# A change to a kernel

A Trainium2 kernel in raw Bass. Each change is traced through the code before it is run; then its result is given, and at the end why.

## The inputs

From the reference program:

~~~python
kernel_name = 'mk_early_fusion_d4_tok_img768_r4_2c52f2'
~~~

The reference program's inputs, by name, type and shape:

~~~text
x: float32 [16, 3, 84, 84]
txt: float32 [16, 77, 192]
L0_tok_conv_w: float32 [192, 3, 16, 16]
L0_tok_conv_b: float32 [192]
L0_tok_pos_table: float32 [1024, 192]
L0_attn_W_qkv: float32 [576, 192]
L0_attn_b_qkv: float32 [576]
L0_ffn_ln1_g: float32 [192]
L0_ffn_ln1_b: float32 [192]
L0_ffn_qkv_w: float32 [192, 576]
L0_ffn_qkv_b: float32 [576]
L0_ffn_proj_w: float32 [192, 192]
L0_ffn_proj_b: float32 [192]
L0_ffn_ln2_g: float32 [192]
L0_ffn_ln2_b: float32 [192]
L0_ffn_gate_w: float32 [192, 8]
L0_ffn_w1: float32 [8, 192, 768]
L0_ffn_b1: float32 [8, 768]
L0_ffn_w2: float32 [8, 768, 192]
L0_ffn_b2: float32 [8, 192]
L1_attn_qkv_w: float32 [576, 192]
L1_attn_qkv_b: float32 [576]
L1_attn_ln_g: float32 [192]
L1_attn_ln_b: float32 [192]
L1_ffn_ln_gamma: float32 [192]
L1_ffn_ln_beta: float32 [192]
L1_ffn_router_w: float32 [192, 8]
L1_ffn_w1: float32 [8, 192, 768]
L1_ffn_w2: float32 [8, 768, 192]
L2_attn_W_q_lin: float32 [192, 192]
L2_attn_b_q_lin: float32 [192]
L2_attn_W_k_lin: float32 [192, 192]
L2_attn_b_k_lin: float32 [192]
L2_attn_W_v_lin: float32 [192, 192]
L2_attn_b_v_lin: float32 [192]
L2_attn_W_q_loc: float32 [192, 192]
L2_attn_b_q_loc: float32 [192]
L2_attn_W_k_loc: float32 [192, 192]
L2_attn_b_k_loc: float32 [192]
L2_attn_W_v_loc: float32 [192, 192]
L2_attn_b_v_loc: float32 [192]
L2_attn_W_out: float32 [192, 192]
L2_attn_b_out: float32 [192]
L2_attn_W_g1: float32 [576, 192]
L2_attn_b_g1: float32 [192]
L2_attn_W_g2: float32 [192, 192]
L2_attn_b_g2: float32 [192]
L2_attn_gamma1: float32 [192]
L2_attn_beta1: float32 [192]
L2_ffn_P: float32 [8, 192, 16]
L2_ffn_C: float32 [8, 64, 16]
L2_ffn_W1: float32 [8, 64, 16, 32]
L2_ffn_b1: float32 [8, 64, 32]
L2_ffn_W2: float32 [8, 64, 32, 16]
L2_ffn_b2: float32 [8, 64, 16]
L2_ffn_G1: float32 [128, 64]
L2_ffn_g1b: float32 [64]
L2_ffn_G2: float32 [64, 192]
L2_ffn_g2b: float32 [192]
L3_attn_w_attn: float32 [192, 576]
L3_attn_w_proj: float32 [192, 192]
L3_attn_b_proj: float32 [192]
L3_ffn_gate_weight: float32 [16, 192]
L3_ffn_Wg: float32 [16, 768, 192]
L3_ffn_Wu: float32 [16, 768, 192]
L3_ffn_Wd: float32 [16, 192, 768]
L3_ffn_Ws_g: float32 [384, 192]
L3_ffn_Ws_u: float32 [384, 192]
L3_ffn_Ws_d: float32 [192, 384]
~~~

## The kernel

This version passes the check below. Parts that the changes do not touch are left out, as marked.

~~~python
import math
from contextlib import ExitStack
import concourse.bass as bass
from concourse import mybir
B = 16
L = 102
NP = 25
D = 192
C = 2
K = D // C
H = 12
HD = D // H
# ... lines 13 to 15 left out
T = B * L
CONV_K = 6
GB = 4
G = B // GB
# ... lines 20 to 22 left out
E01 = 8
F = 768
FM = F // 128
NS = 8
# ... lines 27 to 43 left out
TILES = (2 * T + E01 * 127) // 128
# ... lines 45 to 51 left out
PACKS = {
# ... lines 53 to 67 left out
    "l0r": [("g", K, C), ("b", K, C), ("gate", K, C * E01), ("wide_g", 128, 2), ("wide_b", 128, 2)],
    "l1r": [("g", K, C), ("b", K, C), ("gate", K, C * E01), ("wide_g", 128, 2), ("wide_b", 128, 2)],
# ... lines 70 to 90 left out
    def __init__(self, eng, sem, before=0):
        self.eng, self.sem, self.before, self.n = eng, sem, before, 0
    def done(self, ins):
        ins.then_inc(self.sem, 1)
        self.n += 1
    def wait(self):
        self.eng.wait_ge(self.sem, self.before + self.n)
SEM_BANK = 72
def fill(pe, g, bank, n):
    halves = g["pack_const"][:, 0:256].bitcast(BF16)
    for _ in range(n):
        pe.matmul(bank, halves[:, 0:128], halves[:, :], start=True, stop=True)
# ... lines 103 to 105 left out
        self.bank = g["sem_banks"][g["phases"] % 2]
# ... lines 107 to 110 left out
        for sem in self.used:
# ... lines 112 to 114 left out
    def sb(self, name, shape, dt=F32):
        return self.stack.enter_context(self.nc.sbuf_tensor(f"{self.phase}_{name}", shape, dt))
    def sem(self, name):
        handle = self.nc.alloc_semaphore(f"{self.phase}_{name}", self.bank[len(self.used)])
        self.used.append(handle)
        return handle
# ... lines 121 to 133 left out
        ps = g["ps"]
# ... lines 135 to 180 left out
class Norm:
    def __init__(self, m, g, name, twice=False):
# ... lines 183 to 185 left out
        self.moments = m.sb(name + "_moments", [L, 2, 2])
        self.shifted = m.sb(name + "_shifted", [L, times, 2])
        self.rstd = m.sb(name + "_rstd", [L, times, 2])
# ... lines 189 to 191 left out
    def begin(self, dve, steps, src):
# ... lines 193 to 196 left out
        for j in range(2):
            steps.done(dve.bn_aggr(self.moments[:, j, :], self.stats[:, j, :]))
        steps.wait()
        last = dve.tensor_scalar(self.shifted[:, 0, :], self.moments[:, :, 1], EPS, None, ALU.add)
        if self.twice:
            last = dve.tensor_scalar(self.shifted[:, 1, :], self.moments[:, :, 1], 1.0 + EPS, EPS * EPS, ALU.mult, ALU.add)
        last.then_inc(self.var_ready, 1)
    def apply(self, dve, i, src, dst, time=0):
        dve.wait_ge(self.rstd_ready, i + 1)
        return [dve.tensor_scalar(dst[j], src[j], self.moments[:, j, 0:1], self.rstd[:, time, j:j + 1],
                                  ALU.subtract, ALU.mult) for j in range(2)]
    def pool(self, pool, i):
        pool.wait_ge(self.var_ready, i + 1)
        pool.tensor_tensor(self.rstd[:, :, :], self.shifted[:, :, :], self.neg_half, ALU.pow).then_inc(self.rstd_ready, 1)
def retention(nc, g, dram):
# ... lines 212 to 214 left out
    ps, h = g["ps"], g["h"]
    with ExitStack() as stack:
        m = Memory(nc, g, stack, "ret")
        stats = m.sb("stats", [L, GB, 6])
        moments = m.sb("moments", [L, 2, GB, 2])
        shifted = m.sb("shifted", [L, GB])
        rstd = m.sb("rstd", [L, GB])
# ... lines 222 to 244 left out
        def _(pe):
# ... lines 246 to 291 left out
            fill(pe, g, ps[:, 0, 0, :], 12)
# ... lines 293 to 329 left out
        def _(pool):
            for q in range(G):
                pool.wait_ge(var_ready, q + 1)
                pool.tensor_tensor(rstd[:, :], shifted[:, :], g["const"].at("neg_half16")[:, 0:GB], ALU.pow)\
                    .then_inc(rstd_ready, 1)
        @block.vector
        def _(dve):
            steps = Batch(dve, dve_steps)
            def normalise(q):
# ... lines 339 to 341 left out
                for b in range(GB):
                    steps.done(dve.bn_aggr(moments[:, q % 2, b, :], stats[:, b, :]))
                steps.wait()
                dve.tensor_scalar(shifted[:, :], moments[:, q % 2, :, 1], EPS, None, ALU.add).then_inc(var_ready, 1)
                dve.wait_ge(rstd_ready, q + 1)
                for b in range(GB):
                    dve.tensor_scalar(z[:, q % 2, b, :], h[:, GB * q + b, :], moments[:, q % 2, b, 0:1],
                                      rstd[:, b:b + 1], ALU.subtract, ALU.mult).then_inc(z_ready, 1)
# ... lines 350 to 357 left out
            def decayed(q):
                dve.wait_ge(s_ps, q + 1)
                dve.tensor_tensor(sT[:, :, :], pair_bank(2, L)[:, 0:NG].rearrange("p (b n) -> p b n", b=GB),
                                  w.at("decay").unsqueeze(1).broadcast_to([L, GB, L]), ALU.mult).then_inc(s_ready, 1)
# ... lines 362 to 373 left out
def softmax_attention(nc, g, phase, residual, mask=None, conv=False, project=True, dram=None, experts=None,
# ... lines 375 to 378 left out
    ps, h, x = g["ps"], g["h"], g.get("x")
    two_norms = residual != "plain"
    keep = residual == "keep"
    ahead = 3
    earlier = g["earlier_moves"][experts] if experts else 0
    back = [g["rows_z"], x] if experts else []
    freed = 2
    with ExitStack() as stack:
        m = Memory(nc, g, stack, phase)
        norm = Norm(m, g, "norm", two_norms)
# ... lines 389 to 454 left out
        def _(pe):
# ... lines 456 to 528 left out
            fill(pe, g, ps[:, 0, 0, :], 60 if experts else 12)
# ... lines 530 to 544 left out
            with pe.Fori(0, B // 4) as two:
                for u in range(2):
                    i = 2 * two + u
                    for j in range(2):
# ... lines 549 to 552 left out
                        fill(pe, g, ps[:, j, 0, :], 2)
# ... lines 554 to 565 left out
        def _(act):
            def xT_copies(n, side):
                act.wait_ge(xT_ps, n + 1)
                if two_norms:
# ... lines 570 to 579 left out
            def copies(dst, bias, side):
                for t in range(HT):
# ... lines 582 to 584 left out
                    elif t == 0:
                        act.activation(dst[:, 0:2, :, :].rearrange("p t j n -> p (t j n)"), two_blocks(side), ACT.Copy)
                    elif t == 2:
# ... lines 588 to 628 left out
            with act.Fori(0, B // 4) as two:
                for u in range(2):
                    i = 2 * two + u
                    for j in range(2):
# ... lines 633 to 640 left out
                        elif conv:
# ... lines 642 to 688 left out
        def _(dve):
# ... lines 690 to 700 left out
            def add_rows_back(n, steps):
                dve.wait_ge(rows_back, n + 1)
                for k in range(2):
                    if k:
                        steps.wait()
                    for tile in pair(n):
                        steps.done(dve.scalar_tensor_tensor(h[:, tile, :], back[k][:, tile, :], g["share"][:, k, tile],
                                                            h[:, tile, :], ALU.mult, ALU.add))
# ... lines 709 to 713 left out
            def end(n, par, steps):
                rows = [h[:, tile, :] for tile in pair(n)]
                for ins in norm.apply(dve, n, rows, [z[:, par, j:j + 1, :] for j in range(2)], int(two_norms)):
# ... lines 717 to 743 left out
            def mix(n, par, a, steps):
# ... lines 745 to 749 left out
                steps.done(dve.tensor_scalar(dst, raw, own_w, None, ALU.mult))
                steps.wait()
                dve.scalar_tensor_tensor(dst[:, :, 1:L], raw[:, :, 0:L - 1], side_w, dst[:, :, 1:L], ALU.mult, ALU.add)\
                   .then_inc(left_added, 1)
                dve.wait_ge(left_added, 2 * n + a + 1)
                dve.scalar_tensor_tensor(dst[:, :, 0:L - 1], raw[:, :, 1:L], side_w, dst[:, :, 0:L - 1], ALU.mult, ALU.add)\
                   .then_inc(mixed, 1)
            def below_maximum(n, j):
# ... lines 758 to 762 left out
                for a in range(2):
                    dve.wait_ge(top_ready, 4 * n + 2 * j + a + 1)
                    dve.tensor_tensor(p[:, j, groups(a), :, :], banked(j)[:, groups(a), :, :],
                                      peaks[:, groups(a), :].unsqueeze(3).broadcast_to([L, 2, HT, L]), ALU.subtract)\
                       .then_inc(below_ready, 1)
            def divide(i, j, steps):
# ... lines 769 to 774 left out
                dve.tensor_tensor(into.rearrange("p (r t n) -> p t r n", r=RG, t=HT), heads[:, :, :, 0:HD],
                                  sums.unsqueeze(3).broadcast_to([L, HT, RG, HD]), ALU.mult).then_inc(o_ready, 1)
# ... lines 777 to 818 left out
            with dve.Fori(0, B // 4) as two:
                for u in range(2):
# ... lines 821 to 823 left out
                    for j in range(2):
                        below_maximum(i + j, 1 - j)
                        divide(i, j, steps)
                        if j == (0 if two_norms else 1):
# ... lines 828 to 842 left out
        self.eng, self.sem, self.n = eng, sem, 0
    def done(self, ins):
        ins.then_inc(self.sem, 1)
        self.n += 1
    def wait(self):
        self.eng.wait_ge(self.sem, self.n)
# ... lines 849 to 860 left out
def fusion_and_gates(nc, g, dram):
    w, wf = g["l2a"], g["l2f"]
    ident = g["const"].at("ident")
    ps, h, xT, o = g["ps"], g["h"], g["xT_all"], g["o_all"]
    with ExitStack() as stack:
# ... lines 866 to 880 left out
        moments = m.sb("moments", [L, B, 2])
        shifted = m.sb("shifted", [L, B])
        rstd = m.sb("rstd", [L, B])
# ... lines 884 to 887 left out
        kept = m.sb("kept", [L, B, NS, 8])
# ... lines 889 to 915 left out
        z_stored = [m.sem(f"z_stored{a}") for a in range(2)]
# ... lines 917 to 923 left out
        def pair_at(side, bank, n, width=D):
# ... lines 925 to 927 left out
        def four(q):
            return slice(q * GB, (q + 1) * GB)
# ... lines 930 to 938 left out
        def split(n):
            return n // GB % 2 == 0
        def split_before(n):
            return sum(split(k) for k in range(n))
# ... lines 943 to 946 left out
        def _(sp):
# ... lines 948 to 950 left out
            for c in range(G):
                there = four(c)
                sp.wait_ge(z2_ready, GB * (c + 1))
                sp.wait_ge(z3_ready, GB * (c + 1))
                for n, (p, q) in enumerate(PAIRS):
                    sp.dma_start(g["z_pairs"][:, n * NR:(n + 1) * NR, there, :].rearrange("s k b l -> s k (b l)"),
                                 z_parts[:, c % 2, q - 1, :, :]).then_inc(z_stored[c % 2], 16)
# ... lines 958 to 969 left out
                if c == 1:
                    for a in range(2):
                        sp.wait_ge(z_stored[a], 16 * len(PAIRS))
# ... lines 973 to 978 left out
            for a in range(2):
                sp.wait_ge(z_stored[a], 16 * len(PAIRS) * (G // 2))
# ... lines 981 to 985 left out
        def _(pool):
            pool.memset(lin_v[:, :, D:D + 1], 1.0).then_inc(ones_ready, 1)
            for t in range(B + 2):
                c, e = t // GB, t - 2
                if t % GB == 0 and c < G:
                    pool.wait_ge(var_ready, c + 1)
                    pool.tensor_tensor(rstd[:, four(c)], shifted[:, four(c)], g["const"].at("neg_half16")[:, 0:GB],
                                       ALU.pow).then_inc(rstd_ready, 1)
                n = t - 1
                if 0 <= n < B:
# ... lines 996 to 998 left out
                    pool.tensor_tensor(expo[:, :, :], score[:, n % 2, :, 0:NM], kept[:, n, :, 0:1].broadcast_to([L, NS, NM]),
                                       ALU.subtract).then_inc(below_ready, 1)
                if t < B:
                    pool.wait_ge(z2_ready, t + 1)
                    pool.tensor_tensor(z_parts[:, c % 2, 2, t % GB, :], z_left[:, :], z_parts[:, c % 2, 1, t % GB, :],
                                       ALU.subtract).then_inc(z3_ready, 1)
                if e >= 0 and split(e):
                    pool.wait_ge(g2_ready, split_before(e + 1))
                    pool.tensor_tensor(g_parts[:, e // GB // 2, 2, :, e % GB, :], g_left[:, :, :],
                                       g_parts[:, e // GB // 2, 1, :, e % GB, :], ALU.subtract).then_inc(g3_ready, 1)
        @block.tensor
        def _(pe):
# ... lines 1011 to 1042 left out
            def mix_transposes(q):
# ... lines 1044 to 1046 left out
                for n in range(2 * C):
                    if n >= 2:
                        if n == 2 and q + 1 < G:
                            pe.wait_ge(lin_x_ready, 4 * (q + 2))
                        fill(pe, g, ps[:, 1, 0, :], 4 if n == 2 else 2)
# ... lines 1052 to 1072 left out
            def fused_transposes(q):
                pe.wait_ge(gate_in, q + 1)
                fill(pe, g, ps[:, 0, 0, :], 10)
# ... lines 1076 to 1112 left out
            def step(t):
                biased, shared = (t - 6) // GB if t % GB == 2 else -1, (t - 8) // GB if t % GB == 0 else -1
                if 0 <= t < B:
                    if t % GB == 0:
                        if t // GB + 2 < G:
                            pe.wait_ge(lin_x_ready, 4 * (t // GB + 2) + 2)
                        fill(pe, g, ps[:, 1, 1, :], 10)
# ... lines 1120 to 1144 left out
                if t > B - GB:
                    fill(pe, g, ps[:, 1, 1, :], 4)
# ... lines 1147 to 1187 left out
        def _(act):
# ... lines 1189 to 1228 left out
            def step(t):
# ... lines 1230 to 1243 left out
                if 0 <= t < B:
# ... lines 1245 to 1248 left out
                    if t >= 2 * GB and t % GB == 0:
                        act.wait_ge(z_stored[t // GB % 2], 16 * len(PAIRS) * (t // GB // 2))
# ... lines 1251 to 1262 left out
                if 0 <= n < B:
                    act.wait_ge(gT_ps, n + 1)
                    if split(n):
# ... lines 1266 to 1273 left out
                if 0 <= n < B and split(n):
# ... lines 1275 to 1298 left out
        def _(dve):
# ... lines 1300 to 1317 left out
            def lin_results(q):
# ... lines 1319 to 1328 left out
                for n in range(2):
                    last = dve.tensor_tensor(lin_o[:, 2 * n:2 * n + 2, :], pair_at(1, 1, n),
                                             lin_d[:, 2 * n:2 * n + 2].unsqueeze(2).broadcast_to([L, 2, D]), ALU.mult)
                last.then_inc(lin_o_ready, 1)
            def differences(q):
# ... lines 1334 to 1336 left out
                steps.done(dve.tensor_tensor(diff[:, :, :], lin_o[:, :, :], o[:, four(q), :], ALU.subtract))
            def based(q):
                steps.done(dve.tensor_tensor(h[:, four(q), :], h[:, four(q), :],
# ... lines 1340 to 1348 left out
            def fuse(q):
                dve.wait_ge(gate_open, q + 1)
                steps.wait()
                steps.done(dve.tensor_tensor(diff[:, :, :], diff[:, :, :], gate[:, :, :], ALU.mult))
                steps.wait()
                dve.tensor_tensor(gate[:, :, :], diff[:, :, :], o[:, four(q), :], ALU.add).then_inc(fused_ready, 1)
# ... lines 1355 to 1361 left out
            def spread_of(c):
# ... lines 1363 to 1366 left out
                for b in range(c * GB, (c + 1) * GB):
                    steps.done(dve.bn_aggr(moments[:, b, :], stats[:, b, :]))
                steps.wait()
                dve.tensor_scalar(shifted[:, four(c)], moments[:, four(c), 1], EPS, None, ALU.add).then_inc(var_ready, 1)
            def normed(n):
# ... lines 1372 to 1374 left out
                dve.tensor_scalar(z[:, n % GB, :], h[:, n, :], moments[:, n, 0:1], rstd[:, n:n + 1],
                                  ALU.subtract, ALU.mult).then_inc(z_ready, 1)
            def step(t):
# ... lines 1378 to 1380 left out
                if 0 <= n < B:
# ... lines 1382 to 1387 left out
                    dve.tensor_copy(kept[:, n, :, 0:KEEP], best[:, :, 0:KEEP]).then_inc(best_ready, 1)
                if 0 <= t < B:
# ... lines 1390 to 1393 left out
                    dve.tensor_tensor(z_left[:, :], sT_bank, z_parts[:, t // GB % 2, 0, t % GB, :], ALU.subtract)\
                       .then_inc(z1_left, 1)
                if 0 <= n < B:
# ... lines 1397 to 1399 left out
                    for k in range(NS):
                        last = dve.match_replace(marked[:, k, :], kept[:, n, k, :], score[:, n % 2, k, :], MARK)
                    steps.done(last)
                if 0 <= n < B:
# ... lines 1404 to 1407 left out
                    dve.scalar_tensor_tensor(chosen[:, n % 2, :, :], marked[:, :, 0:NM], MARK, expo[:, :, :],
                                             ALU.is_ge, ALU.mult).then_inc(chosen_ready, 1)
                e = t - 2
                if 0 <= e < B and split(e):
# ... lines 1412 to 1415 left out
                    dve.tensor_tensor(g_left[:, :, :], gT_split, g_parts[:, e // GB // 2, 0, :, e % GB, :], ALU.subtract)\
                       .then_inc(g1_left, 1)
                c = (t - 4) // GB
                if t % GB == 0 and 0 <= c < G:
                    mine = kept[:, four(c), :, :].rearrange("p b s k -> p (b s) k")
                    if c:
                        steps.wait()
                    dve.tensor_tensor(few[:, :, :], mine[:, :, 0:KEEP], mine[:, :, 0:1].broadcast_to([L, GB * NS, KEEP]),
                                      ALU.subtract).then_inc(few_ready, 1)
# ... lines 1425 to 1440 left out
            steps.done(dve.memset(kept[:, :, :, KEEP:8], NEVER))
# ... lines 1442 to 1484 left out
def routed_experts(nc, g, dram, phase, pack, func, two_norms, sub_parts=False):
    w, const = g[pack], g["const"]
    ident, iota = const.at("ident"), const.at("iota")
    bias = "b2" in g["down_fields"][phase]
    ps, h, x = g["ps"], g["h"], g["x"]
    xs, ys = g["xs"], g["ys"]
    width = g["down_width"][phase]
    NE = B * E01
    with ExitStack() as stack:
        m = Memory(nc, g, stack, phase)
        neg_half = const.at("neg_half16")
        norms = 1 + two_norms
        stats = m.sb("stats", [L, B, 6])
        moments = m.sb("moments", [L, B, 2])
        shifted = m.sb("shifted", [L, norms, B])
        rstd = m.sb("rstd", [L, norms, B])
        z = g["rows_z"]
        xT = m.sb("xT", [K, C, B * L])
        logits = m.sb("logits", [L, B, E01])
        best = m.sb("best", [L, B, 8])
        place = m.sb("place", [L, B, 8], U32)
        placef = m.sb("placef", [L, B, 2])
        gap = m.sb("gap", [L, B])
# ... lines 1508 to 1513 stand in the diff
        held = m.sb("held", [L, E01])
        enough = m.sb("enough", [L, E01, 13])
        tiles_of = [m.sb(f"tiles_of{n}", [L, 4 + E01]) for n in range(2)]
        rank = m.sb("rank", [L, B, E01])
        where = m.sb("where", [L, B, 2, E01])
        slotf = m.sb("slotf", [L, B, 2])
        slot = g["slot"]
        split = m.sb("split", [L, 2, B * 2], U32)
        splitf = m.sb("splitf", [L, 2, B * 2])
        named = m.sb("named", [L, B * 2, 2, TILES], BF16)
        token_sums = m.sb("token_sums", [128, 2 * TILES])
        tokens = m.sb("tokens", [128, TILES], U32)
        passed = m.sb("passed", [1, TILES, E01])
        ownerf = m.sb("ownerf", [1, TILES])
        owner = m.sb("owner", [1, TILES], mybir.dt.int32)
        up = m.sb("up", [128, 3, F + F // 2])
        down = m.sb("down", [128, E01, width])
        xt = m.sb("xt", [128, 3, 2 * WIDE])
# ... lines 1532 to 1540 stand in the diff
        z_ready, xT_ps, xT_ready = m.sem("z_ready"), m.sem("xT_ps"), m.sem("xT_ready")
        logits_ps, gap_ready, ratio_ready = m.sem("logits_ps"), m.sem("gap_ready"), m.sem("ratio_ready")
        both_ready, count_ps, slot_ready = m.sem("both_ready"), m.sem("count_ps"), m.sem("slot_ready")
# ... lines 1544 to 1551 stand in the diff
        xtT_ps, xtT_ready = m.sem("xtT_ps"), m.sem("xtT_ready")
        hid_ps, hid_ready, y_ps, y_ready = m.sem("hid_ps"), m.sem("hid_ready"), m.sem("y_ps"), m.sem("y_ready")
        stored = [m.sem(f"stored{j}") for j in range(2)]
        if sub_parts:
            raw_loaded, part_steps = m.sem("raw_loaded"), m.sem("part_steps")
            raw = g["pack_l0f"][:, 0:NM * 32]
            parts = sub_up_parts(g)
        block = stack.enter_context(nc.Block())
        def down_at(expert, name):
            start, cols = g["down_fields"][phase][name]
            return down[:, ds(expert, 1), start:start + cols].squeeze(1)
        def expert_of(eng, i):
            return eng.value_load(owner[0:1, i:i + 1], min_val=0, max_val=E01 - 1)
        def four(q):
            return slice(q * GB, (q + 1) * GB)
# ... lines 1567 to 1573 stand in the diff
            return ps[:, 0, 2 * (i % 2) + half, 0:3 * 128]
        def y_bank(i):
            return ps[:, 1, 2 + i % 2, 0:D]
        @block.sync
        def _(sp):
            def load_up(i):
                if i >= 3:
                    sp.wait_ge(hid_ps, 2 * (i - 2))
                sp.dma_start(up[:, i % 3, :],
                             dram[phase + "_up"][ds(expert_of(sp, i), 1)].rearrange("e p n -> p (e n)"))\
                  .then_inc(up_loaded[i % 3], 16)
            def store(i):
                sp.wait_ge(y_ready, i + 1)
                sp.dma_start(ys[i * 128:(i + 1) * 128, :], y[:, i % 2, :]).then_inc(stored[i % 2], 16)
            for e in range(E01):
                sp.dma_start(down[:, e, :], dram[phase + "_down"][e]).then_inc(down_loaded, 16)
            if sub_parts:
                sp.dma_start(raw, dram["sub_up"]).then_inc(raw_loaded, 16)
            sp.wait_ge(z_ready, B)
            rows = xs.rearrange("(b t) d -> t b d", b=B)
            sp.dma_start(rows[:, :, 0:D], z[:, 0:B, :]).then_inc(z_stored, 16)
            sp.dma_start(rows[:, :, D:2 * WIDE], z[:, 0:B, WIDE:D]).then_inc(z_stored, 16)
            sp.wait_ge(owner_ready, 1)
            for i in range(3):
                load_up(i)
            for i in range(TILES):
                if i + 3 < TILES:
# ... lines 1601 to 1603 left out
            store(TILES - 1)
            if sub_parts:
                sp.wait_ge(part_steps, 20)
            for j in range(2):
                sp.wait_ge(stored[j], 16 * ((TILES + 1 - j) // 2))
        @block.gpsimd
        def _(pool):
            for q in range(G):
                pool.wait_ge(var_ready, q + 1)
                pool.tensor_tensor(rstd[:, :, four(q)], shifted[:, :, four(q)],
                                   neg_half[:, 0:norms * GB].rearrange("p (a n) -> p a n", a=norms), ALU.pow)\
                    .then_inc(rstd_ready, 1)
            pool.wait_ge(z_stored, 32)
            pool.wait_ge(tokens_ready, 1)
            def split_quarter(n):
# ... lines 1619 to 1621 left out
                elif n >= 4:
# ... lines 1623 to 1626 left out
                else:
                    pool.tensor_tensor(raw[:, quarter], raw[:, quarter], part, ALU.subtract).then_inc(part_steps, 1)
            for i in range(TILES):
# ... lines 1630 to 1637 left out
        def _(pe):
# ... lines 1639 to 1645 left out
            def up_products(i):
                pe.wait_ge(xtT_ready, i + 1)
                pe.wait_ge(up_loaded[i % 3], 16 * (i // 3 + 1))
                if i >= 2:
                    pe.wait_ge(hid_ready, 2 * (i - 1))
                for half in range(2):
                    for t in range(3):
                        n = 3 * half + t
                        pe.matmul(hid_bank(i, half)[:, t * 128:(t + 1) * 128], up[:, i % 3, n * 128:(n + 1) * 128],
                                  xtT[:, i % 2, 0, :], start=(t == 0), stop=False, skip_group_check=True)
                for t in range(3):
                    for half in range(2):
                        rows = slice(REST * half, REST * (half + 1))
                        last = pe.matmul(hid_bank(i, half)[:, t * 128:(t + 1) * 128],
                                         up[rows, i % 3, F + t * 128:F + (t + 1) * 128], xtT[rows, i % 2, 1, :],
                                         start=False, stop=(t == 2), tile_position=(REST * half, 0), skip_group_check=True)
                        if t == 2:
                            last.then_inc(hid_ps, 1)
            def down_products(i, expert):
                pe.wait_ge(hid_ready, 2 * (i + 1))
                if i >= 2:
                    pe.wait_ge(y_ready, i - 1)
                wd = down_at(expert, "w")
                for t in range(FM):
# ... lines 1670 to 1676 stand in the diff
                for b in range(GB):
                    pe.wait_ge(z_ready, q * GB + b + 1)
                    for c in range(C):
                        last = pe.transpose(z_bank(q, c)[:, b * L:(b + 1) * L], z[:, q * GB + b, c * K:(c + 1) * K],
                                            ident[0:L, 0:L])
                last.then_inc(xT_ps, 1)
            def gate_products(q):
                pe.wait_ge(xT_ready, q + 1)
                for b in range(GB):
                    for c in range(C):
                        last = pe.matmul(logits_at(q)[:, b * E01:(b + 1) * E01],
                                         xT[:, c, (q * GB + b) * L:(q * GB + b + 1) * L],
                                         w.at("gate", C)[:, c, :], start=(c == 0), stop=(c == C - 1))
                last.then_inc(logits_ps, 1)
            turn_rows(0)
# ... lines 1692 to 1703 stand in the diff
                    pe.wait_ge(at_row_ready, n // 8 + 1)
                last = pe.matmul(ps[:, 1, 2, 0:2 * TILES], at_row[:, n, :],
                                 named[:, n, :, :].rearrange("p a i -> p (a i)"), start=(n == 0), stop=(n == 2 * B - 1))
            last.then_inc(tokens_ps, 1)
            pe.wait_ge(tokens_ready, 1)
            fill(pe, g, ps[:, 0, 0, :], 12)
            pe.wait_ge(owner_ready, 1)
            pe.wait_ge(down_loaded, 16 * E01)
            transposes(0)
            for i in range(TILES):
                up_products(i)
                if i + 1 < TILES:
                    transposes(i + 1)
                if i:
                    down_products(i - 1, expert_of(pe, i - 1))
            down_products(TILES - 1, expert_of(pe, TILES - 1))
        @block.scalar
        def _(act):
            for q in range(G):
                act.wait_ge(xT_ps, q + 1)
                for c in range(C):
                    last = act.activation(xT[:, c, q * NG:(q + 1) * NG], z_bank(q, c), ACT.Identity,
                                          scale=w.at("g")[:, c:c + 1], bias=w.at("b")[:, c:c + 1])
                last.then_inc(xT_ready, 1)
            act.wait_ge(gap_ready, 1)
            act.activation(ratio[:, :], gap[:, :], ACT.Exp).then_inc(ratio_ready, 1)
            if bias:
                act.wait_ge(owner_ready, 1)
                act.wait_ge(down_loaded, 16 * E01)
            for i in range(TILES):
# ... lines 1734 to 1743 left out
                                                  func, bias=b1[:, n:n + 1])
                    else:
                        last = act.activation(hidden[:, i % 2, 3 * half:3 * half + 3, :].rearrange("p t n -> p (t n)"),
                                              hid_bank(i, half), func)
                    last.then_inc(hid_ready, 1)
        @block.vector
        def _(dve):
            steps = Batch(dve, dve_steps)
            source = h if two_norms else x
            def spread_of(q):
                for b in range(q * GB, (q + 1) * GB):
                    steps.done(dve.bn_stats(stats[:, b, :], source[:, b, :]))
                steps.wait()
                for b in range(q * GB, (q + 1) * GB):
                    steps.done(dve.bn_aggr(moments[:, b, :], stats[:, b, :]))
                steps.wait()
                last = dve.tensor_scalar(shifted[:, 0, four(q)], moments[:, four(q), 1], EPS, None, ALU.add)
                if two_norms:
                    last = dve.tensor_scalar(shifted[:, 1, four(q)], moments[:, four(q), 1], 1.0 + EPS, EPS * EPS,
                                             ALU.mult, ALU.add)
                last.then_inc(var_ready, 1)
            def scaled(q):
                dve.wait_ge(rstd_ready, q + 1)
# ... lines 1767 to 1779 stand in the diff
                steps.wait()
                for b in range(q * GB, (q + 1) * GB):
                    last = dve.max(best[:, b, :], logits[:, b, :])
                steps.done(last)
                steps.wait()
                for b in range(q * GB, (q + 1) * GB):
                    last = dve.max_index(place[:, b, :], best[:, b, :], logits[:, b, :])
                steps.done(last)
            for n in range(2):
                dve.memset(before[n][:, 0:8, :], 0.0)
                steps.done(dve.memset(tiles_of[n][:, 0:4], 0.0))
            spread_of(0)
            for q in range(G):
# ... lines 1793 to 1805 stand in the diff
            steps.wait()
            steps.done(dve.tensor_tensor(picked[:, :, :, :].rearrange("p b k e -> p (b k) e"),
                                         iota[:, 0:E01].unsqueeze(1).broadcast_to([L, 2 * B, E01]),
                                         placef[:, :, :].rearrange("p b k -> p (b k)").unsqueeze(2)
                                         .broadcast_to([L, 2 * B, E01]), ALU.is_equal))
            steps.wait()
            dve.tensor_tensor(both[:, :, :], picked[:, :, 0, :], picked[:, :, 1, :], ALU.add).then_inc(both_ready, 1)
            dve.wait_ge(ratio_ready, 1)
            steps.done(dve.tensor_scalar(total[:, :], ratio[:, :], 1.0, None, ALU.add))
            steps.wait()
            steps.done(dve.reciprocal(share[:, 0, 0:B], total[:, :]))
            steps.wait()
            steps.done(dve.tensor_tensor(share[:, 1, 0:B], share[:, 0, 0:B], ratio[:, :], ALU.mult))
            dve.wait_ge(count_ps, 1)
            steps.done(dve.tensor_copy(before[0][:, 8:8 + B, :].rearrange("p b e -> p (b e)"), ps[0:L, 1, 1, 0:NE]))
            for n, far in enumerate((1, 2, 4, 8)):
                steps.wait()
                steps.done(dve.tensor_tensor(before[(n + 1) % 2][:, 8:8 + B, :], before[n % 2][:, 8:8 + B, :],
                                             before[n % 2][:, 8 - far:8 + B - far, :], ALU.add))
            steps.wait()
            steps.done(dve.tensor_scalar(held[:, :], before[0][:, 8 + B - 1, :], 1.0 / 128, None, ALU.mult))
            steps.done(dve.tensor_tensor(rank[:, :, :], ps[0:L, 1, 1, NE:2 * NE].rearrange("p (b e) -> p b e", b=B),
                                         before[0][:, 7:7 + B, :], ALU.add))
            steps.wait()
            steps.done(dve.tensor_tensor(enough[:, :, :], held[:, :].unsqueeze(2).broadcast_to([L, E01, 13]),
                                         iota[:, 0:13].unsqueeze(1).broadcast_to([L, E01, 13]), ALU.is_gt))
            steps.wait()
            steps.done(dve.tensor_reduce(tiles_of[0][:, 4:4 + E01], enough[:, :, :], AX.X, ALU.add))
            for n, far in enumerate((1, 2, 4)):
                steps.wait()
                steps.done(dve.tensor_tensor(tiles_of[(n + 1) % 2][:, 4:4 + E01], tiles_of[n % 2][:, 4:4 + E01],
                                             tiles_of[n % 2][:, 4 - far:4 + E01 - far], ALU.add))
            steps.wait()
            steps.done(dve.scalar_tensor_tensor(rank[:, :, :],
                                                tiles_of[1][:, 3:3 + E01].unsqueeze(1).broadcast_to([L, B, E01]), 128.0,
                                                rank[:, :, :], ALU.mult, ALU.add))
            steps.wait()
            for k in range(2):
                last = dve.tensor_tensor(where[:, :, k, :], picked[:, :, k, :], rank[:, :, :], ALU.mult)
            steps.done(last)
            steps.wait()
            steps.done(dve.tensor_reduce(slotf[:, :, :].rearrange("p b k -> p (b k)"),
                                         where[:, :, :, :].rearrange("p b k e -> p (b k) e"), AX.X, ALU.add))
            steps.wait()
            dve.tensor_copy(slot[:, :], slotf[:, :, :].rearrange("p b k -> p (b k)")).then_inc(slot_ready, 1)
            dve.wait_ge(slot_ready, 1)
# ... lines 1852 to 1859 stand in the diff
            dve.tensor_tensor(named[:, :, 0, :], at_tile[:, :, :],
                              const.at("sample").unsqueeze(2).broadcast_to([L, 2 * B, TILES]), ALU.mult)
            dve.tensor_scalar(named[:, :, 1, :], at_tile[:, :, :], const.at("token"), None, ALU.mult)\
               .then_inc(named_ready, 1)
            for n in range(0, 2 * B, 8):
                dve.tensor_tensor(at_row[:, n:n + 8, :], iota.unsqueeze(1).broadcast_to([L, 8, 128]),
                                  splitf[:, 1, n:n + 8].unsqueeze(2).broadcast_to([L, 8, 128]), ALU.is_equal)\
                   .then_inc(at_row_ready, 1)
            steps.done(dve.tensor_tensor(passed[:, :, :], iota[0:1, 0:TILES].unsqueeze(2).broadcast_to([1, TILES, E01]),
                                         tiles_of[1][0:1, 4:4 + E01].unsqueeze(1).broadcast_to([1, TILES, E01]),
                                         ALU.is_ge))
            steps.wait()
            steps.done(dve.tensor_reduce(ownerf[:, :], passed[:, :, :], AX.X, ALU.add))
            steps.wait()
            steps.done(dve.tensor_scalar(ownerf[:, :], ownerf[:, :], float(E01 - 1), None, ALU.min))
            steps.wait()
            dve.tensor_copy(owner[:, :], ownerf[:, :]).then_inc(owner_ready, 1)
            dve.wait_ge(tokens_ps, 1)
            dve.tensor_copy(token_sums[:, :], ps[:, 1, 2, 0:2 * TILES]).then_inc(sums_kept, 1)
            dve.wait_ge(sums_kept, 1)
            dve.scalar_tensor_tensor(tokens[:, :], token_sums[:, 0:TILES], float(L), token_sums[:, TILES:2 * TILES],
                                     ALU.mult, ALU.add).then_inc(tokens_ready, 1)
            def rows_turned(i):
                dve.wait_ge(xtT_ps, i + 1)
                if i >= 2:
                    dve.wait_ge(hid_ps, 2 * (i - 1))
                for c in range(C):
                    last = dve.tensor_scalar(xtT[:, i % 2, c, :], turned(i)[:, c * 128:(c + 1) * 128],
                                             w.at("wide_g")[:, c:c + 1], w.at("wide_b")[:, c:c + 1], ALU.mult, ALU.add)
                last.then_inc(xtT_ready, 1)
            def result(i):
                if bias:
                    b2 = down_at(expert_of(dve, i), "b2")
                dve.wait_ge(y_ps, i + 1)
                if i >= 2:
                    dve.wait_ge(stored[i % 2], 16 * (i // 2))
                if bias:
                    last = dve.tensor_tensor(y[:, i % 2, :], y_bank(i), b2, ALU.add)
                else:
                    last = dve.tensor_copy(y[:, i % 2, :], y_bank(i))
                last.then_inc(y_ready, 1)
            rows_turned(0)
            if bias:
                dve.wait_ge(owner_ready, 1)
                dve.wait_ge(down_loaded, 16 * E01)
            for i in range(TILES):
                if i + 1 < TILES:
# ... lines 1907 to 1913 stand in the diff
def sub_down_load(eng, dram, k, tile, sem):
    first = 4 * (k // 2) + k % 2
    eng.dma_start(tile[:, :, :, :].rearrange("p s t r -> p s (t r)"),
                  dram["sub_down"].rearrange("p (s n) -> p s n", s=NS)[:, first:first + 3:2, :]).then_inc(sem, 16)
def sub_part_loads(eng, g, half, k, z_tile, g_tile, sem):
    first, there = 4 * (k // 2) + k % 2, slice(half * HALF, (half + 1) * HALF)
    eng.dma_start(z_tile[:, :, :, :], g["z_pairs"][first:first + 3:2, :, there, :].rearrange("s k b l -> k s b l"))\
       .then_inc(sem, 16)
    for a in range(3):
        for n in range(2):
            rows = 64 * (k % 2) + 32 * n
            eng.dma_start(g_tile[32 * a:32 * (a + 1), n, :, :],
                          g["g_parts"][a, rows:rows + 32, k // 2, half * HALF:half * HALF + GB, :])\
               .then_inc(sem, 16)
def sub_experts(nc, g, dram):
    w = g["l2f"]
    ps, h = g["ps"], g["h"]
    gates, kept, group, ring, ahead = 3, 4, 4, 8, 8
    order = [(half, r, odd, t, pair) for half in range(2) for r in range(2) for odd in range(2)
             for t in range(MT) for pair in range(2)]
    pairs, per_sum_bank = len(order), len(order) // 2
    groups, in_bank = pairs // 2, pairs // 8
    with ExitStack() as stack:
        m = Memory(nc, g, stack, "l2s")
# ... lines 1938 to 1946 left out
        hidden = m.sb("hidden", [128, kept, 2, NG])
# ... lines 1948 to 1996 left out
        def _(pe):
# ... lines 1998 to 2052 left out
            for p in range(pairs):
# ... lines 2054 to 2057 left out
                elif p >= 3:
                    second(p // 2 - 1)
            second(groups - 1)
            fill(pe, g, ps[:, 0, 2, :], 8)
# ... lines 2062 to 2069 left out
        def _(act):
            for p, (half, r, odd, t, pair) in enumerate(order):
                s = 4 * r + 2 * pair + odd
                act.wait_ge(up_ps, p + 1)
                if p >= kept:
                    act.wait_ge(gated_ready, 2 * ((p - kept) // 2) + 1 + pair)
                    if not pair:
                        act.wait_ge(late_ready, (p - kept) // 2 + 1)
                act.activation(hidden[:, p % kept, :, :], ps[:, 0, 2 * (p % 2):2 * (p % 2) + 2, 0:NG],
# ... lines 2079 to 2086 left out
        def _(pool):
            for q in range(G):
                four = slice(q * GB, (q + 1) * GB)
                pool.tensor_tensor(h[:, four, :], h[:, four, :], w.at("g2b").unsqueeze(1).broadcast_to([L, GB, D]), ALU.add)\
                    .then_inc(based, 1)
            for n in range(groups):
# ... lines 2093 to 2095 left out
                pool.tensor_tensor(gated[:, (4 * n + 1) % ring, :], hidden[:, 2 * n % kept, 1, :], whole[:, n % ahead, 0, :],
                                   ALU.mult).then_inc(late_ready, 1)
        @block.vector
        def _(dve):
            def add_sums(n):
# ... lines 2101 to 2105 left out
                dve.tensor_tensor(part, part, per_sum[:, half, r, :, :], ALU.mult).then_inc(comb_ready, 1)
            for n in range(groups):
                dve.wait_ge(hid_ready, 2 * n + 1)
                dve.wait_ge(gate_ps, n + 1)
                dve.tensor_tensor(gated[:, 4 * n % ring, :], hidden[:, 2 * n % kept, 0, :], gate_bank(n),
                                  ALU.mult).then_inc(gated_ready, 1)
# ... lines 2112 to 2116 left out
                dve.tensor_tensor(gated[:, at:at + 2, :], hidden[:, (2 * n + 1) % kept, :, :], whole[:, n % ahead, 1:3, :],
                                  ALU.mult).then_inc(gated_ready, 1)
# ... lines 2119 to 2125 left out
def chosen_feed_forward(nc, g, dram, out):
    w = g["l3f"]
    ident = g["const"].at("ident")
    ps, h = g["ps"], g["h"]
# ... lines 2130 to 2132 left out
    with ExitStack() as stack:
# ... lines 2134 to 2137 left out
        moments = m.sb("moments", [L, B, 2])
        shifted = m.sb("shifted", [L, B])
        rstd = m.sb("rstd", [L, B])
# ... lines 2141 to 2219 left out
        def _(pe):
# ... lines 2221 to 2236 left out
            fill(pe, g, ps[:, 1, 3, :], 24)
            for q in range(G):
# ... lines 2239 to 2241 left out
                else:
                    fill(pe, g, ps[:, 1, 3, :], 8)
# ... lines 2244 to 2266 left out
            fill(pe, g, ps[:, 0, 3, :], 24)
# ... lines 2268 to 2316 left out
            fill(pe, g, ps[:, 1, 2, :], 24)
# ... lines 2318 to 2362 left out
        def _(pool):
            for q in range(G):
                four = slice(q * GB, (q + 1) * GB)
                pool.wait_ge(var_ready, q + 1)
                pool.tensor_tensor(rstd[:, four], shifted[:, four], g["const"].at("neg_half16")[:, four], ALU.pow)\
                    .then_inc(rstd_ready, 1)
            for q in range(G):
                for t in range(SM):
# ... lines 2371 to 2373 left out
                    pool.tensor_tensor(hidden[:, q % 2, t, :], act_gate[:, q % 2, t, :], act_up[:, q % 2, t, :],
                                       ALU.mult).then_inc(hidden_ready, 1)
# ... lines 2376 to 2401 left out
        def _(dve):
            norms = Batch(dve, norm_steps)
            def group_moments(q):
                four = range(q * GB, (q + 1) * GB)
                for b in four:
                    norms.done(dve.bn_stats(stats[:, b, :], h[:, b, :]))
                norms.wait()
                for b in four:
                    norms.done(dve.bn_aggr(moments[:, b, :], stats[:, b, :]))
                norms.wait()
                dve.tensor_scalar(shifted[:, q * GB:(q + 1) * GB], moments[:, q * GB:(q + 1) * GB, 1], EPS, None, ALU.add)\
                   .then_inc(var_ready, 1)
            def normalised(q):
                dve.wait_ge(rstd_ready, q + 1)
                for b in range(q * GB, (q + 1) * GB):
                    dve.tensor_scalar(x[:, b, :], h[:, b, :], moments[:, b, 0:1], rstd[:, b:b + 1],
                                      ALU.subtract, ALU.mult).then_inc(z_ready, 1)
# ... lines 2419 to 2447 left out
            def keep_larger(far, own, other, into):
# ... lines 2449 to 2462 left out
                steps.done(dve.tensor_tensor(at(ahead), v0, v1, ALU.subtract))
                steps.done(dve.tensor_tensor(at(between), p0, p1, ALU.subtract))
# ... lines 2465 to 2468 left out
                steps.done(dve.scalar_tensor_tensor(at(ahead), at(ahead), 2.0 ** 126, at(between), ALU.mult, ALU.subtract))
                steps.wait()
                steps.done(dve.scalar_tensor_tensor(at(ahead), at(ahead), 0.0, at(between), ALU.is_gt, ALU.mult))
                steps.wait()
                steps.done(dve.tensor_tensor(at0, at(ahead), p1, ALU.add))
                if far is not None:
                    steps.done(dve.tensor_tensor(at1, p0, at(ahead), ALU.subtract))
# ... lines 2476 to 2491 left out
            steps.done(dve.tensor_tensor(apart[:, :, :], front, later[:, :, :], ALU.subtract))
            steps.wait()
            steps.done(dve.tensor_tensor(apart[:, :, :], apart[:, :, :], first[:, :, :], ALU.mult))
# ... lines 2495 to 2497 left out
            def weighted(e):
# ... lines 2499 to 2501 left out
                for a in range(2):
                    last = dve.tensor_scalar(part[:, e % 2, a, :], part_bank(e)[:, a * D:(a + 1) * D],
                                             chosen_score[:, a, e:e + 1], None, ALU.mult)
                last.then_inc(part_ready, 1)
            for e in range(E3):
                for t in range(FM):
# ... lines 2508 to 2511 left out
                    dve.tensor_tensor(expert_hidden[:, e % 2, t, :, :].rearrange("p a n -> p (a n)"),
                                      expert_gate[:, n % 4, :], up_bank(n)[:, 2 * L:4 * L], ALU.mult).then_inc(up_used, 1)
# ... lines 2514 to 2516 left out
def build(nc, dram, out):
    with ExitStack() as stack, ExitStack() as to_layer_1, ExitStack() as to_sub_experts:
        g = {"h": stack.enter_context(nc.sbuf_tensor("h", [L, B + PADS, D], F32)),
             "ps": stack.enter_context(nc.psum_tensor("ps", [128, 2, 4, 512], F32)),
# ... lines 2521 to 2538 left out
        g["ys"] = nc.dram_tensor("slots_out", [TILES * 128, D], F32).ap()
# ... lines 2540 to 2571 left out
def kernel(**inputs):
# ... lines 2573 to 2597 left out
    steps = np.arange(L)
# ... lines 2599 to 2680 left out
    arrays = {"txt": a["txt"], "l3_gate": up(a["L3_ffn_Wg"].transpose(0, 2, 1), False),
# ... lines 2682 to 2684 left out
              "l0_down": np.concatenate([down(a["L0_ffn_w2"]), a["L0_ffn_b1"].reshape(E01, FM, 128).transpose(0, 2, 1),
                                         np.broadcast_to(a["L0_ffn_b2"][:, None, :], (E01, 128, D))], 2),
# ... lines 2687 to 2702 left out
~~~

## The check

Each version is built for the chip and then run in the instruction-level simulator with its race detector on. The run must end, and the outputs must be finite and agree with the reference within bounds. A version can fail by a data race, a semaphore race, a deadlock, NaN or inf, wrong values, a read of memory that it has not written, or a refusal by the build. The simulator fills memory that was never written with NaN and refuses most reads of bytes that still belong to an earlier tile.

## Change 1, to the kernel above

~~~diff
--- before.py
+++ after.py
@@ -1508,6 +1508,8 @@
         ratio = m.sb("ratio", [L, B])
         total = m.sb("total", [L, B])
         share = g["share"]
+        if two_norms:
+            more, below = m.sb("more", [L, B]), m.sb("below", [L, B])
         picked = m.sb("picked", [L, B, 2, E01])
         both = m.sb("both", [L, B, E01])
         before = [m.sb(f"before{n}", [L, 8 + B, E01]) for n in range(2)]
@@ -1532,9 +1534,9 @@
         xtT = m.sb("xtT", [128, 2, 2, 128])
         hidden = m.sb("hidden", [128, 2, FM, 128])
         y = m.sb("y", [128, 2, D])
-        at_row = x[:, 0:B, :].rearrange("p b d -> p (b d)")[:, 0:B * 128].bitcast(BF16)\
+        at_row = z[:, 0:B, :].rearrange("p b d -> p (b d)")[:, 0:B * 128].bitcast(BF16)\
                                    .rearrange("p (n r) -> p n r", n=2 * B)
-        at_tile = x[:, 0:B, :].rearrange("p b d -> p (b d)")[:, B * 128:B * 128 + B * TILES].bitcast(BF16)\
+        at_tile = z[:, 0:B, :].rearrange("p b d -> p (b d)")[:, B * 128:B * 128 + B * TILES].bitcast(BF16)\
                                     .rearrange("p (n i) -> p n i", n=2 * B)
         dve_steps = m.sem("dve_steps")
         var_ready, rstd_ready = m.sem("var_ready"), m.sem("rstd_ready")
@@ -1544,8 +1546,9 @@
         owner_ready = m.sem("owner_ready")
         x_loaded, earlier = g["x_loaded"], g["earlier_moves"][phase]
         z_stored, at_row_ready, named_ready = m.sem("z_stored"), m.sem("at_row_ready"), m.sem("named_ready")
+        h_kept = m.sem("h_kept")
         tokens_ps, tokens_ready = m.sem("tokens_ps"), m.sem("tokens_ready")
-        sums_kept = m.sem("sums_kept")
+        sums_kept, split_ready = m.sem("sums_kept"), m.sem("split_ready")
         x_before = 16 * (TILES // 3) * earlier
         up_loaded = [m.sem(f"up_loaded{j}") for j in range(3)]
         down_loaded = m.sem("down_loaded")
@@ -1567,7 +1570,7 @@
         def z_bank(q, c):
             return ps[0:K, 0, 2 * (q % 2) + c, 0:NG]
         def logits_at(q):
-            return ps[0:L, 1, q, 0:GB * E01]
+            return ps[0:L, 1, 0, q * GB * E01:(q + 1) * GB * E01]
         def turned(i):
             return ps[:, 1, i % 2, 0:2 * 128]
         def hid_bank(i, half):
@@ -1670,7 +1673,7 @@
                     last = pe.matmul(y_bank(i), hidden[:, i % 2, t, :], wd[:, t * D:(t + 1) * D],
                                      start=(t == 0), stop=(t == FM - 1))
                 last.then_inc(y_ps, 1)
-            fill(pe, g, ps[:, 0, 0, :], 28)
+            fill(pe, g, ps[:, 1, 3, :], 20)
             def turn_rows(q):
                 if q >= 2:
                     pe.wait_ge(xT_ready, q - 1)
@@ -1692,12 +1695,15 @@
             for q in range(G):
                 if q + 1 < G:
                     turn_rows(q + 1)
+                    fill(pe, g, ps[:, 1, 3, :], 4)
                 gate_products(q)
+            fill(pe, g, ps[:, 1, 3, :], 12)
             pe.wait_ge(both_ready, 1)
             flat = both[:, :, :].rearrange("p b e -> p (b e)")
             pe.matmul(ps[0:L, 1, 1, 0:NE], const.at("ones"), flat, start=True, stop=True)
             pe.matmul(ps[0:L, 1, 1, NE:2 * NE], const.at("earlier"), flat, start=True, stop=True)\
               .then_inc(count_ps, 1)
+            fill(pe, g, ps[:, 1, 3, :], 16)
             pe.wait_ge(named_ready, 1)
             for n in range(2 * B):
                 if n % 8 == 0:
@@ -1767,13 +1773,12 @@
                 for b in range(q * GB, (q + 1) * GB):
                     dve.tensor_scalar(z[:, b, :], source[:, b, :], moments[:, b, 0:1], rstd[:, norms - 1, b:b + 1],
                                       ALU.subtract, ALU.mult).then_inc(z_ready, 1)
-                if two_norms:
-                    for b in range(q * GB, (q + 1) * GB):
-                        steps.done(dve.tensor_scalar(x[:, b, :], source[:, b, :], moments[:, b, 0:1], rstd[:, 0, b:b + 1],
-                                                     ALU.subtract, ALU.mult))
-                    steps.wait()
-            def kept(q):
-                steps.done(dve.tensor_tensor(h[:, four(q), :], h[:, four(q), :], x[:, four(q), :], ALU.add))
+            def kept(i):
+                if two_norms and 0 <= i < B:
+                    dve.tensor_scalar(h[:, i, :], h[:, i, :], more[:, i:i + 1], below[:, i:i + 1], ALU.mult, ALU.subtract)\
+                       .then_inc(h_kept, 1)
+                elif not two_norms and 0 <= i < G:
+                    dve.tensor_tensor(h[:, four(i), :], h[:, four(i), :], x[:, four(i), :], ALU.add).then_inc(h_kept, 1)
             def two_best(q):
                 dve.wait_ge(logits_ps, q + 1)
                 steps.done(dve.tensor_copy(logits[:, four(q), :].rearrange("p b e -> p (b e)"), logits_at(q)))
@@ -1793,13 +1798,11 @@
                 if q + 1 < G:
                     spread_of(q + 1)
                 scaled(q)
-                if q:
-                    kept(q - 1)
-            two_best(0)
-            two_best(1)
-            two_best(2)
-            kept(G - 1)
-            two_best(3)
+            if two_norms:
+                steps.done(dve.tensor_scalar(more[:, :], rstd[:, 0, :], 1.0, None, ALU.add))
+                steps.done(dve.tensor_tensor(below[:, :], moments[:, :, 0], rstd[:, 0, :], ALU.mult))
+            for q in range(G):
+                two_best(q)
             dve.tensor_tensor(gap[:, :], best[:, :, 1], best[:, :, 0], ALU.subtract).then_inc(gap_ready, 1)
             steps.wait()
             steps.done(dve.tensor_copy(placef[:, :, :], place[:, :, 0:2]))
@@ -1852,8 +1855,9 @@
             dve.tensor_scalar(split[:, 0, :], slot[:, :], 7, None, ALU.logical_shift_right)
             steps.done(dve.tensor_scalar(split[:, 1, :], slot[:, :], 127, None, ALU.bitwise_and))
             steps.wait()
-            steps.done(dve.tensor_copy(splitf[:, :, :], split[:, :, :]))
-            steps.wait()
+            dve.tensor_copy(splitf[:, :, :], split[:, :, :]).then_inc(split_ready, 1)
+            dve.wait_ge(split_ready, 1)
+            dve.wait_ge(z_stored, 32)
             steps.done(dve.tensor_tensor(at_tile[:, :, :], iota[:, 0:TILES].unsqueeze(1).broadcast_to([L, 2 * B, TILES]),
                                          splitf[:, 0, :].unsqueeze(2).broadcast_to([L, 2 * B, TILES]), ALU.is_equal))
             steps.wait()
@@ -1907,7 +1911,9 @@
                     rows_turned(i + 1)
                 if i:
                     result(i - 1)
+                kept(i - 4)
             result(TILES - 1)
+            dve.wait_ge(h_kept, B if two_norms else G)
 def sub_up_load(eng, g, k, tile, sem):
     first = 4 * (k // 2) + k % 2
     eng.dma_start(tile[:, :, :], g["up_pairs"][first:first + 3:2, :, :].rearrange("s k n -> k s n")).then_inc(sem, 16)
~~~

### Trace

1. The hunks, in order.
- H1: new SBUF tiles `more`, `below` [L, B] when `two_norms`.
- H2: `at_row`, `at_tile` now alias `z` (`g["rows_z"]`) instead of `x`.
- H3: new semaphores `h_kept`, `split_ready`.
- H4: `logits_at(q)` moves from bank (1, q), columns 0:32, to bank (1, 0), columns 32q:32q+32.
- H5: the opening `fill` moves from bank (0, 0) to (1, 3), 20 matmuls.
- H6: new fills into (1, 3): 4 after each `turn_rows(q + 1)`, 12 before the `both_ready` wait, 16 after the `count_ps` matmul.
- H7: the writes of `x` in `scaled` go; `kept(i)` is rewritten and increments `h_kept`.
- H8: `kept` calls leave the opening; `more`, `below` are computed; `two_best(0..3)` run in a loop.
- H9: `split_ready` replaces a `steps` pair; new `dve.wait_ge(z_stored, 32)`.
- H10: `kept(i - 4)` in the tile loop; final wait on `h_kept`.

2. H4, the writers. With GB = 4 and E01 = 8, each group holds 32 columns. q = 0 takes 0:32, q = 1 takes 32:64, q = 2 takes 64:96, q = 3 takes 96:128, all in `ps[0:L, 1, 0, ...]`. That is one bank, partitions 0 to 101, all four quadrants. Before the change each q had its own bank. TensorE order is now: `turn_rows(0)`, then `turn_rows(1)`, fill, `gate_products(0)`, `turn_rows(2)`, fill, `gate_products(1)`, `turn_rows(3)`, fill, `gate_products(2)`, `gate_products(3)`. The only wait in `gate_products(q)` is `pe.wait_ge(xT_ready, q + 1)`. `turn_rows(q)` waits on `xT_ready` and `z_ready`. Each group ends with `last.then_inc(logits_ps, 1)`.

3. H4, do the values survive? Each b opens with `start=(c == 0)` and closes at c = 1 before the next b opens. The Trainium skill, "PSUM — Partial Sum Buffer", states that a first matmul clears the written-bits of its bank and not the data. Columns of finished groups therefore stay readable, and no two groups are open together. The accumulation is sound.

4. H4, the reader. `two_best(q)` does `dve.wait_ge(logits_ps, q + 1)` and then `dve.tensor_copy(logits[...], logits_at(q))`. Is the read for q = 0 ordered against the writes for q = 1, 2, 3?
- VectorE side: the copy needs `logits_ps >= 1`, which only `gate_products(0)` supplies. Nothing earlier on VectorE waits for a later group: `spread_of` and `scaled` wait on `steps` and `rstd_ready` only.
- TensorE side: `gate_products(1)` needs `xT_ready >= 2`, from ScalarE, which needs `xT_ps >= 2`, which needs `z_ready >= 8`. `gate_products(3)` needs `z_ready >= 16`, supplied by `scaled(3)`. All of those VectorE increments come before `two_best(0)`. The copy increments only `dve_steps`, which TensorE never waits on. The first TensorE wait that follows the copies is `both_ready`, after all four groups.

So copy(0) is unordered against groups 1 to 3, copy(1) against groups 2 and 3, copy(2) against group 3. Only copy(3), at `logits_ps >= 4`, is clean.

5. Does the overlap occur in time? After `scaled(3)` VectorE runs two small ops with two norms, none with one norm, and then copy(0). `gate_products(3)` must still pass through `turn_rows(3)`, four fill matmuls, `gate_products(2)` and two ScalarE activations. Group 3, and probably group 2, is thus written into bank (1, 0) while VectorE is inside `two_best(0..2)`. The columns are disjoint. The same skill page warns that two engines on one bank and quadrant collide even at disjoint columns, and that PSUM is to be guarded by bank and not by address. A TensorE write and a VectorE read of bank (1, 0) with no semaphore between them is a bank conflict.

6. H5 and H6, the fills. `fill` writes 128 partitions from a [128, 256] moving operand; the call form is unchanged. Who else uses (1, 3)? Formerly `logits_at(3)`, now moved away. `y_bank(i)` is (1, 3) for odd i, first at `down_products(1)`, far later on TensorE, whose matmuls complete in program order, and it opens with `start=(t == 0)`. VectorE reads (1, 1) at `count_ps` and (1, 2) at `tokens_ps`, other banks. The fills carry no waits and meet no reader. Later `turned(0)` writes (1, 0) after `both_ready`, which follows all four copies through `steps.wait()`.

7. H2 and H9. `at_row` covers fp32 columns 0:2048 of `z`. TILES = (3264 + 1016) // 128 = 33, so `at_tile` covers 2048:2576, inside 16 × 192 = 3072. Earlier readers of `z`:
- the two stores, each `then_inc(z_stored, 16)`; only these two increment it, so `z_stored >= 32` means both landed, and the wait stands before the `at_tile` write;
- the TensorE transposes, which precede the `count_ps` matmul that VectorE waits for;
- VectorE's own writes in `scaled`, covered through `z_ready` and `z_stored`.

`splitf` is read after `dve.wait_ge(split_ready, 1)`. The stores wait only on `z_ready >= B`, so the new wait forms no cycle.

8. H7 and H8, two norms. The old result was h + (h − mean) · rstd0. The new one is h · (1 + rstd0) − mean · rstd0, the same up to rounding. `more` and `below` read `rstd` after `rstd_ready >= 4` in `scaled(3)`, and `moments` after the `steps.wait()` in `spread_of`. They are first read in the tile loop, behind many `steps.wait()` calls. Both scalars are fp32 [L, 1] operands in SBUF. The removed `steps.wait()` in `scaled` guarded the removed `x` writes. The write of `h` in `kept` follows the reads in `scaled`, ordered via `z_ready` and `z_stored >= 32`.

9. H7, one norm. `kept(i)` adds `x` into `h`; `x` is no longer overwritten by `at_row`, which is why H2 frees it. Lines 1630 to 1637, the GpSimd loop, are left out, so its targets cannot be checked.

10. H10, counts. i runs 0 to 32, so `kept` receives −4 to 28. With two norms it acts for 0 to 15 (i = 4 to 19): 16 increments, matching B. With one norm it acts for 0 to 3 (i = 4 to 7): 4 increments, matching G. The final wait is met in both cases.

11. H1 and H3, resources. The tiles add 128 bytes per partition. Semaphores in this phase: 10 up to `owner_ready`, 3 more, `h_kept`, 2 for tokens, 2 for sums and split, 3 + 1 for loads, 6, 2 stored, 2 optional, giving 32 against `SEM_BANK = 72`.

12. Weighing. Steps 6 to 11 close on printed waits and counts. The one open finding is in steps 4 and 5: the logits copies for q = 0 to 2 read bank (1, 0) with no order against the later gate matmuls into that bank. The missing order holds on every schedule and is met early in the first routed-expert phase. The bytes are disjoint, so the outcome depends on the conflict being judged per bank, as the hardware rule is. The forecast is a data race in the form of a PSUM bank conflict.

Verdict before the run: it fails with a data race (chance of passing: 17 in 100).

### Result

The version failed with a data race.

~~~text
PsumBankConflict: PSUM bank conflict (core 0): DVE READ(ps) and the earlier PE WRITE(ps) both use PSUM bank 4, partitions 0-31, and nothing orders them: the earlier instruction is PE instruction #1200 and engine DVE is only synchronized with PE instructions through #1184.
Prior Instruction I-2251 :  PE Matmult out=[dt.float32@ps_set+2088:[[4096, 102], [1, 8]]] in=[dt.float32@pack_l0r_set+12:[[24, 96], [1, 8]], dt.float32@l0_xT_set+2142:[[3264, 96], [1, 102]]] start_tensor_calc=False stop_tensor_calc=True tile_size=(128, 128) tile_position=(0, 0) 
Current Instruction I-6679 : DVE TensorCopy wait:S[l0_logits_ps]>=1 out=[dt.float32@l0_logits_set:[[128, 102], [1, 32]]] in=[dt.float32@ps_set+2048:[[4096, 102], [1, 32]]]  update:S[l0_dve_steps]++1
~~~

## Trying a fix

Steps 4 and 5 found it. Column 2088 − 2048 = 40 and `start_tensor_calc=False` make #1200 `gate_products(1)`, b = 1, c = 1; I-6679 is `two_best(0)`, waiting for `l0_logits_ps` ≥ 1. Every logits copy must wait for group G, keeping (1, 3) for fills.

~~~diff
--- before.py
+++ after.py
@@ -1781,5 +1781,5 @@
                     dve.tensor_tensor(h[:, four(i), :], h[:, four(i), :], x[:, four(i), :], ALU.add).then_inc(h_kept, 1)
             def two_best(q):
-                dve.wait_ge(logits_ps, q + 1)
+                dve.wait_ge(logits_ps, G)
                 steps.done(dve.tensor_copy(logits[:, four(q), :].rearrange("p b e -> p (b e)"), logits_at(q)))
                 steps.wait()
~~~

At `logits_ps` ≥ 4 the last gate matmul is complete, so all four copies read bank 4 with no write to it open. The gate products need only `z_ready` and `xT_ready`, both supplied before `two_best(0)`, so no cycle forms. `turned(0)` still follows `both_ready`. Buffer sizes and counts stay. The remaining risk is a hidden second fault around the reused `z` or the left-out GpSimd lines; the printed waits cover the visible uses. Chance of passing: 87 in 100.

The patched version passed the check.

The run confirms that waiting for all four groups removes the conflict; the patched version was not run on a chip. The patch cures the fault and gives up the overlap of the first three logits copies with later gate products. "Every logits copy must wait for group G" misstates it: groups are 0 to 3, G is the count, copy(3) already waited for 4, and separate banks, with the fills moved out of (1, 3), are an alternative. "Both supplied before `two_best(0)`" holds for `z_ready` only: ScalarE supplies `xT_ready`, and nothing places that before `two_best(0)`. No cycle forms all the same, because `xT_ready` needs only `z_ready` and the TensorE transposes, and none of these waits for a logits copy.

## Why change 1 failed

The deciding rule comes from the Trainium skill, "PSUM — Partial Sum Buffer": two engines must be ordered per bank and quadrant, not per address. Before the change, each group's own bank made `dve.wait_ge(logits_ps, q + 1)` enough.

A chip is harmed when the accesses overlap in time: that page reports a collision error and wrong reads.

The trace in hindsight. Step 4 decided it, with the bank rule in step 5. Step 5's timing guess stays untested: the message reports missing order, not when the accesses ran.

Two statements are false, neither affecting the outcome. Step 6, "a [128, 256] moving operand": 256 columns bitcast to BF16 give [128, 512]. Step 11, "10 up to `owner_ready`" and "giving 32": the counts are 13 and 35, still under 72.

The message settles step 12's doubt: the checker judges by bank and partitions, not by column. Step 9 could not check the left-out GpSimd lines, so step 12's "Steps 6 to 11 close on printed waits and counts" claims too much; the patched version keeps that code, which clears it in the simulator only. The trace named no second fault, and the run showed none.

To carry over. When a change packs several matmul outputs into one PSUM bank, check that each VectorE or ScalarE access to that bank is ordered, directly or through other waits, against every TensorE write to the same bank and quadrant, including those to other columns. A wait that counts only the reader's own group is then too small, unless the later groups' writes wait for that read.
